# A change to a kernel

A Trainium2 kernel in raw Bass. Each change is traced through the code before it is run; then its result is given, and at the end why.

## The inputs

The reference program's inputs, by name, type and shape:

~~~text
L0_attn_x: float32 [8, 256, 128]
L0_attn_w_qkv: float32 [384, 128]
L0_attn_w_out: float32 [128, 128]
L0_ffn_router_w: float32 [128, 8]
L0_ffn_w_in: float32 [8, 128, 128]
L0_ffn_b_in: float32 [8, 128]
L0_ffn_w_out: float32 [8, 128, 128]
L0_ffn_b_out: float32 [8, 128]
~~~

## The kernel

This version passes the check below. Parts that the changes do not touch are left out, as marked.

~~~python
import concourse.bass as bass
from concourse import mybir
from contextlib import ExitStack
F32 = mybir.dt.float32
F32R = mybir.dt.float32r
BF16 = mybir.dt.bfloat16
ALU = mybir.AluOpType
ACT = mybir.ActivationFunctionType
X_AXIS = mybir.AxisListType.X
P = 128
B = 8
T = 256
E = 128
H = 16
D = E // H
NX = 8
PARTS = 3
BLK = PARTS * D
ROWS = PARTS * BLK
GB = 32
KROWS = ROWS + PARTS
QUADS = H // 4
HALF = H // 2
TILES = B * T // P
CH = 512
CT = CH // P
NCH = B * T // CH
VW = 32
SCALE = 1.0 / float(D) ** 0.5
EPS = 1e-5
GATES_AFTER = 5
LOAD_WARM_UP = 7
WARM_UP = 34
MASKED = -(2.0 ** 100)
HEAD = 1
class Batch:
    def __init__(self, pair, parity):
        self.pair, self.parity = pair, parity
    def plus(self, k):
        t = self.parity + k
        return Batch(self.pair + t // 2, t % 2)
    def times(self, per, more=0):
        return self.pair * (2 * per) + (per * self.parity + more)
def wait_apart(engine, semaphore, value, passed):
    engine.wait_ge(semaphore, value)
    engine.sem_inc(passed, 1)
def attention_moe(nc, x_t, x, wqkv_t, wout_t, router_w, w_in, b_in_t, w_out, b_out, out):
    q_scratch = nc.dram_tensor("q_scratch", [2 * PARTS * E, T], BF16, kind="Internal").ap()
    k_scratch = nc.dram_tensor("k_scratch", [2 * (2 * PARTS - 1) * E, T], BF16, kind="Internal").ap()
    with ExitStack() as ctx:
        def sb(name, shape, dt=F32):
            return ctx.enter_context(nc.sbuf_tensor(name, shape, dt))
        def sem(name):
            return ctx.enter_context(nc.semaphore(name))
        bank = [ctx.enter_context(nc.psum_tensor(f"bank{i}", [P, 512], F32)) for i in range(8)]
        score_bank, st_bank, o_bank = bank[0:3], bank[3:5], bank[5]
        misc = bank[6:8]
        hid_bank = [bank[2], bank[0]]
        y_bank = [bank[1], bank[3], bank[4], bank[5]]
        gate_bank, bias_bank = bank[6], bank[7]
        ident = sb("ident", [P, P])
        ident_bf = sb("ident_bf", [P, P], BF16)
        mask_first = sb("mask_first", [P, P], BF16)
        mask_second = sb("mask_second", [P, 2, 64], BF16)
        idle_rows = sb("idle_rows", [P, CH], BF16)
        half_power = sb("half_power", [P, CT])
        wqkv_sb = sb("wqkv_sb", [P, 3 * E])
        wout_sb = sb("wout_sb", [P, E])
        router_sb = sb("router_sb", [P, NX])
        b_in_sb = sb("b_in_sb", [P, NX])
        b_out_rows = sb("b_out_rows", [PARTS * GB, E])
        b_out_rest = sb("b_out_rest", [PARTS * GB, E])
        b_out_part = sb("b_out_part", [PARTS * GB, E], BF16)
        b_out_stack = sb("b_out_stack", [PARTS * GB, E], BF16)
        w_in_sb = sb("w_in_sb", [P, NX, P])
        w_in_hi = sb("w_in_hi", [P, NX, P], F32R)
        w_in_lo = sb("w_in_lo", [P, NX, P], F32R)
        w_out_sb = sb("w_out_sb", [P, NX, E])
        x_t_sb = sb("x_t_sb", [P, B * T])
        xt_sb = [sb(f"x_cols{i}", [P, T]) for i in range(2)]
        x_sb = [sb(f"x_rows{i}", [P, 2, E]) for i in range(2)]
        parts = [sb(f"parts{i}", [P, PARTS, 2, T], BF16) for i in range(2)]
        rest = sb("rest", [P, 2, T])
        qs = [[sb(f"qs{i}{h}", [P, HALF, T], BF16) for h in range(2)] for i in range(2)]
        ks = [[sb(f"ks{i}{h}", [P, HALF, T], BF16) for h in range(2)] for i in range(2)]
        v_sb = [sb(f"v{i}", [P, 2, H, VW]) for i in range(2)]
        neg_max = sb("neg_max", [P, 2, H])
        max_rest = sb("max_rest", [P, 2, HALF])
        max_parts = sb("max_parts", [P, 2, PARTS, HALF], BF16)
        max_t = [sb(f"max_t{h}", [PARTS * HALF, T], BF16) for h in range(2)]
        probs = [sb(f"probs{g}", [P, 3, 4, P]) for g in range(QUADS)]
        o_t = sb("o_t", [P, 2, T])
        inv_sum = sb("inv_sum", [P, 2, H])
        attn = sb("attn", [P, 2, E])
        attn_t = sb("attn_t", [P, T])
        resid = sb("resid", [P, 2, E])
        stats = sb("stats", [P, 2, 6])
        moments = sb("moments", [P, 2, 2])
        var_eps = sb("var_eps", [P, 2])
        rstd = sb("rstd", [P, 2])
        x1 = sb("x1_rows", [P, TILES, E])
        x1_pair = sb("x1_pair", [P, 2, E])
        x1_t = sb("x1_t", [P, T])
        x1_hi = sb("x1_hi", [P, B * T], F32R)
        x1_lo = sb("x1_lo", [P, B * T], F32R)
        logits = sb("logits", [P, TILES, NX])
        route = [sb(f"route{i}", [P, TILES, NX]) for i in range(6)]
        row_stat = [sb(f"row_stat{i}", [P, TILES]) for i in range(6)]
        rank_w = sb("rank_w", [P, TILES, NX])
        gate = sb("gate", [P, TILES, NX])
        gate_c = sb("gate_c", [P, CT, NX])
        gate_next = sb("gate_next", [P, CT, NX])
        gate_rest = sb("gate_rest", [P, CT, NX])
        gate_parts = sb("gate_parts", [P, CT, PARTS, GB], BF16)
        gate_t = sb("gate_t", [PARTS * GB, CH], BF16)
        hid = [sb(f"hid{i}", [P, CH]) for i in range(2)]
        stats2 = sb("stats2", [P, CT, 6])
        moments2 = sb("moments2", [P, CT, 2])
        var2 = sb("var2", [P, CT])
        rstd2 = sb("rstd2", [P, CT])
        shift2 = sb("shift2", [P, CT])
        y_sb = sb("y_sb", [P, CT, E])
        qkv_w_loaded, out_w_loaded, moe_w_loaded = sem("qkv_w_loaded"), sem("out_w_loaded"), sem("moe_w_loaded")
        x_t_loaded = [sem(f"x_t_loaded{i}") for i in range(3)]
        xt_loaded = [sem(f"xt_loaded{i}") for i in range(2)]
        x_loaded = [sem(f"x_loaded{i}") for i in range(2)]
        consts_ready = sem("consts_ready")
        sp_passed, pool_passed, dve_passed = sem("sp_passed"), sem("pool_passed"), sem("dve_passed")
        idle_zeroed = sem("idle_zeroed")
        base_ready, ones_ready = sem("base_ready"), sem("ones_ready")
        v_zeroed, v_ones = sem("v_zeroed"), sem("v_ones")
        maxima, x1_kept = sem("maxima"), sem("x1_kept")
        qk_projected, v_projected = sem("qk_projected"), sem("v_projected")
        part_top, part_rest, part_mid, part_low = sem("part_top"), sem("part_rest"), sem("part_mid"), sem("part_low")
        scratch_written = [sem(f"scratch_written{i}") for i in range(2)]
        stacked = [[sem(f"stacked{i}{h}") for h in range(2)] for i in range(2)]
        v_padded = sem("v_padded")
        scores_ready = sem("scores_ready")
        max_top, max_rested, max_mid, max_split = sem("max_top"), sem("max_rested"), sem("max_mid"), sem("max_split")
        max_turned, max_copied = sem("max_turned"), sem("max_copied")
        max_stacked = [[sem(f"max_stacked{i}{h}") for h in range(2)] for i in range(2)]
        st_ready, exp_done, masked, pv_done = sem("st_ready"), sem("exp_done"), sem("masked"), sem("pv_done")
        o_copied, o_turned, sums_inverted, normed = sem("o_copied"), sem("o_turned"), sem("sums_inverted"), sem("normed")
        attn_turned, attn_copied, projected = sem("attn_turned"), sem("attn_copied"), sem("projected")
        resid_done, stats_done, moments_done = sem("resid_done"), sem("stats_done"), sem("moments_done")
        eps_added, rstd_done, x1_done = sem("eps_added"), sem("rstd_done"), sem("x1_done")
        x1_turned, x1_copied, x1_hi_done, x1_lo_done = sem("x1_turned"), sem("x1_copied"), sem("x1_hi_done"), sem("x1_lo_done")
        logits_ready, logits_copied = sem("logits_ready"), sem("logits_copied")
        w_hi_done, w_lo_done = sem("w_hi_done"), sem("w_lo_done")
        routing, route_shifted, route_exp, gate_done = sem("routing"), sem("route_shifted"), sem("route_exp"), sem("gate_done")
        rank_ready = sem("rank_ready")
        b_out_loaded = sem("b_out_loaded")
# ... lines 153 to 160 left out
        FULL = dict(proj=True, score=True, prob=True, tail=True, turn=True, pv_last=True)
        STEPS_BEFORE = [
            (0, dict(FULL, proj=False, prob=False, tail=False, turn=False, pv_last=False)),
            (1, dict(FULL, tail=False, turn=False, pv_last=False)),
            (2, dict(FULL, turn=False)),
        ]
        LOOP_STEPS = (3, 7)
        STEPS_AFTER = [
            (7, dict(FULL, proj=False)),
            (8, dict(FULL, proj=False, score=False)),
        ]
        LAST = Batch(B // 2 - 1, 1)
        LAST_BUT_1 = Batch(B // 2 - 1, 0)
        EARLY, LATE = slice(0, TILES // 2), slice(TILES // 2, TILES)
        def st_banks(spare):
            return st_bank + score_bank[0:2] if spare else st_bank
        def all_steps(engine, step):
            for s, on in STEPS_BEFORE:
                step(Batch(s // 2, s % 2), on, s)
            with engine.Fori(LOOP_STEPS[0] // 2, LOOP_STEPS[1] // 2) as pair:
                step(Batch(pair, 1), FULL, None)
                step(Batch(pair, 1).plus(1), FULL, None)
            for s, on in STEPS_AFTER:
                step(Batch(s // 2, s % 2), on, s)
        @block.sync
        def _(sp):
            def load_xt(b):
                sp.dma_start(xt_sb[b.parity][:, :], x_t[:, bass.ds(b.times(T), T)]).then_inc(xt_loaded[b.parity], 16)
            def load_x(b):
                sp.dma_start(x_sb[b.parity][:, :, :],
                             x[bass.ds(b.times(T), T), :].rearrange("(n p) e -> p n e", p=P)) \
                    .then_inc(x_loaded[b.parity], 16)
            def write_parts(b):
                par = b.parity
                q0, k0 = par * PARTS * E, par * (2 * PARTS - 1) * E
                sp.wait_ge(part_low, b.times(1, 1))
                sp.dma_start(q_scratch[q0:q0 + PARTS * E, :].rearrange("(a r) t -> r a t", a=PARTS),
                             parts[par][:, :, 0, :]).then_inc(scratch_written[par], 16)
                sp.dma_start(k_scratch[k0:k0 + PARTS * E, :].rearrange("(a r) t -> r a t", a=PARTS),
                             parts[par][:, :, 1, :]).then_inc(scratch_written[par], 16)
                sp.dma_start(k_scratch[k0 + PARTS * E:k0 + (2 * PARTS - 1) * E, :]
                             .rearrange("(a r) t -> r a t", a=PARTS - 1),
                             parts[par][:, 0:PARTS - 1, 1, :]).then_inc(scratch_written[par], 16)
            def stack(b, h, in_use):
                par = b.parity
                if h == 0:
                    wait_apart(sp, scratch_written[par], b.pair * 48 + 48, sp_passed)
                if in_use:
                    sp.wait_ge(st_ready, b.plus(-2).times(H, HALF * (h + 1)))
                for scratch, operand, copies, step_r in ((q_scratch, qs, PARTS, 0), (k_scratch, ks, 2 * PARTS - 1, D * H * T)):
                    at = par * copies * E * T + h * HALF * T
                    sp.dma_start(operand[par][h][0:ROWS, :, :],
                                 bass.AP(scratch.tensor, scratch.offset + at, [[step_r, PARTS], [H * T, BLK], [1, HALF * T]])) \
                        .then_inc(stacked[par][h], 16)
            b0, b1 = Batch(0, 0), Batch(0, 1)
            def stack_max(b, h):
                sp.wait_ge(max_copied, b.times(2, h + 1))
                sp.dma_start(qs[b.parity][h][ROWS:KROWS, :, :], max_t[h][:, :]).then_inc(max_stacked[b.parity][h], 16)
            sp.dma_start(wqkv_sb[:, :], wqkv_t).then_inc(qkv_w_loaded, 16)
            sp.dma_start(x_t_sb[:, 0:T], x_t[:, 0:T]).then_inc(x_t_loaded[0], 16)
            sp.dma_start(x_t_sb[:, T:2 * T], x_t[:, T:2 * T]).then_inc(x_t_loaded[1], 16)
# ... lines 222 to 229 left out
            sp.wait_ge(b_out_zeroed, 1)
            for i in range(PARTS):
                sp.dma_start(b_out_rows[i * GB:i * GB + PARTS * NX, :],
                             bass.AP(b_out.tensor, b_out.offset, [[0, PARTS], [E, NX], [1, E]])).then_inc(b_out_loaded, 16)
            sp.wait_ge(ones_ready, 2)
            write_parts(b0)
            stack(b0, 0, False)
            write_parts(b1)
            stack(b0, 1, False)
            sp.wait_ge(ones_ready, 4)
            stack(b1, 0, False)
            stack(b1, 1, False)
            def step(s, on, n):
                if n == 1:
                    sp.dma_start(w_in_sb[:, :, :], w_in.rearrange("e d h -> d e h")).then_inc(moe_w_loaded, 16)
                    sp.dma_start(w_out_sb[:, :, :], w_out.rearrange("e h d -> h e d")).then_inc(moe_w_loaded, 16)
                if n == B:
                    stack_max(s.plus(-1), 1)
                if on["proj"]:
                    write_parts(s.plus(1))
                if n is None or 3 <= n <= B:
                    wait_apart(sp, resid_done, s.plus(-3).times(1, 1), sp_passed)
                    load_x(s.plus(-1))
                if on["proj"]:
                    wait_apart(sp, v_projected, s.plus(-1).times(1, 1), sp_passed)
                    load_xt(s.plus(1))
                    stack(s.plus(1), 0, True)
                if on["score"]:
                    stack_max(s, 0)
                if on["proj"]:
                    stack(s.plus(1), 1, True)
            all_steps(sp, step)
            with sp.Fori(0, NCH) as c:
                for half in range(2):
                    wait_apart(sp, y_normed, c * CT + (2 * half + 2), sp_passed)
                    sp.dma_start(out[bass.ds(c * CH + half * (CH // 2), CH // 2), :].rearrange("(n p) e -> p n e", p=P),
                                 y_sb[:, 2 * half:2 * half + 2, :]).then_inc(stored[half], 16)
            for half in range(2):
                sp.wait_ge(stored[half], NCH * 16)
        @block.gpsimd
        def _(pool):
            pool.sem_inc(x1_kept, HEAD)
            pool.memset(b_out_rows[:, :], 0.0).then_inc(b_out_zeroed, 1)
            pool.memset(ident[:, :], 0.0).then_inc(base_ready, 1)
            pool.memset(ident_bf[:, :], 0.0).then_inc(base_ready, 1)
            pool.memset(mask_first[:, :], 0.0).then_inc(base_ready, 1)
            pool.memset(mask_second[:, :, :], 0.0).then_inc(base_ready, 1)
            pool.memset(half_power[:, :], -0.5).then_inc(base_ready, 1)
            pool.wait_ge(base_ready, 5)
            for m in (ident, ident_bf):
                pool.affine_select(out=m[:, :], in_=m[:, :], compare_op=ALU.not_equal, fill=1.0, base=0,
                                   pattern=[[-1, P]], channel_multiplier=1).then_inc(consts_ready, 1)
            pool.affine_select(out=mask_first[:, :], in_=mask_first[:, :], compare_op=ALU.is_ge, fill=MASKED, base=0,
                               pattern=[[-1, P]], channel_multiplier=1).then_inc(consts_ready, 1)
            for lo in (0, 64):
                pool.wait_ge(consts_ready, 3 + lo // 32)
                part = mask_second[lo:lo + 64, 0, :]
                pool.affine_select(out=part, in_=part, compare_op=ALU.is_gt, fill=MASKED, base=0,
                                   pattern=[[1, 64]], channel_multiplier=-1).then_inc(consts_ready, 1)
                part = mask_second[lo:lo + 64, 1, :]
                pool.affine_select(out=part, in_=part, compare_op=ALU.is_ge, fill=MASKED, base=0,
                                   pattern=[[-1, 64]], channel_multiplier=1).then_inc(consts_ready, 1)
            pool.wait_ge(consts_ready, 7)
            for par in range(2):
                pool.memset(v_sb[par][:, :, :, :], 0.0).then_inc(v_zeroed, 1)
            pool.wait_ge(v_zeroed, 2)
            for par in range(2):
                for kt in range(2):
                    for s in range(2):
                        ones = v_sb[par][:, kt, :, :].rearrange("p (t s j) c -> p t s j c", t=2, s=2)[:, :, s, :, (D + 1) * s + D]
                        pool.memset(ones, 1.0).then_inc(v_ones, 1)
            for e in range(NX):
                pool.memset(rank_w[:, :, e:e + 1], float(NX - e)).then_inc(rank_ready, 1)
            pool.memset(gate_parts[:, :, :, :], 0.0).then_inc(gate_pad, 1)
            def stack_b_out():
                pool.wait_ge(b_out_loaded, 16 * PARTS)
                pool.tensor_copy(b_out_part[:, :], b_out_rows[:, :]).then_inc(b_out_steps, 1)
                pool.wait_ge(b_out_steps, 1)
                pool.tensor_tensor(b_out_rest[:, :], b_out_rows[:, :], b_out_part[:, :], ALU.subtract).then_inc(b_out_steps, 1)
                pool.tensor_copy(b_out_stack[0:GB, :], b_out_rows[0:GB, :]).then_inc(b_out_steps, 1)
                pool.wait_ge(b_out_steps, 3)
                pool.tensor_copy(b_out_part[:, :], b_out_rest[:, :]).then_inc(b_out_steps, 1)
                pool.wait_ge(b_out_steps, 4)
                pool.tensor_copy(b_out_stack[GB:2 * GB, :], b_out_rest[GB:2 * GB, :]).then_inc(b_out_steps, 1)
                pool.wait_ge(b_out_steps, 5)
                pool.tensor_tensor(b_out_stack[2 * GB:3 * GB, :], b_out_rest[2 * GB:3 * GB, :], b_out_part[2 * GB:3 * GB, :],
                                   ALU.subtract).then_inc(b_out_steps, 1)
                pool.wait_ge(b_out_steps, 6)
            def split_gates(c, halves_done):
                def block(a):
                    return gate_parts[:, :, :, a * NX:(a + 1) * NX]
                def thrice(ap):
                    return ap.unsqueeze(2).to_broadcast([P, CT, PARTS, NX])
                pool.wait_ge(gate_done, halves_done)
                if not isinstance(c, int) or c > 0:
                    wait_apart(pool, gate_turned, c, pool_passed)
                pool.tensor_copy(gate_next[:, :, :], gate[:, bass.ds(c * CT, CT), :]).then_inc(gate_split, 1)
                wait_apart(pool, gate_split, c * 5 + 1, pool_passed)
                pool.tensor_copy(block(0), thrice(gate_next[:, :, :])).then_inc(gate_split, 1)
                pool.wait_ge(gate_split, c * 5 + 2)
                pool.tensor_tensor(gate_rest[:, :, :], gate_next[:, :, :], gate_parts[:, :, 0, 0:NX], ALU.subtract).then_inc(gate_split, 1)
                wait_apart(pool, gate_split, c * 5 + 3, pool_passed)
                pool.tensor_copy(block(1), thrice(gate_rest[:, :, :])).then_inc(gate_split, 1)
                pool.wait_ge(gate_split, c * 5 + 4)
                pool.tensor_tensor(block(2), thrice(gate_rest[:, :, :]), block(1), ALU.subtract).then_inc(gate_split, 1)
            def first_deviation(b):
                wait_apart(pool, moments_done, b.times(2, 2), pool_passed)
                pool.tensor_scalar(var_eps[:, :], moments[:, :, 1], EPS, None, ALU.add).then_inc(eps_added, 1)
                pool.wait_ge(eps_added, b.times(1, 1))
                pool.tensor_tensor(rstd[:, :], var_eps[:, :], half_power[:, 0:2], ALU.pow).then_inc(rstd_done, 1)
            def keep_x1(b):
                pool.wait_ge(x1_done, b.times(2, 2))
                pool.tensor_copy(x1[:, bass.ds(b.times(2), 2), :], x1_pair[:, :, :]).then_inc(x1_kept, 1)
            def step(s, on, n):
                if on["turn"]:
                    first_deviation(s.plus(-3))
                for g in range(QUADS):
                    if on["prob"]:
                        b = s.plus(-1)
                        wait_apart(pool, exp_done, b.times(H, 4 * g + 4), pool_passed)
                        own, other = probs[g][:, 0:3:2, :, :], probs[g][:, 1, :, :]
                        pool.affine_select(out=own, in_=own, compare_op=ALU.is_ge,
                                           fill=0.0, base=0, pattern=[[0, 2], [0, 4], [1, P]],
                                           channel_multiplier=-1).then_inc(masked, 1)
                        pool.affine_select(out=other, in_=other, compare_op=ALU.is_gt,
                                           fill=0.0, base=0, pattern=[[0, 4], [-1, P]],
                                           channel_multiplier=1).then_inc(masked, 1)
                    if g == 1 and on["turn"]:
                        keep_x1(s.plus(-3))
            stack_b_out()
            all_steps(pool, step)
            first_deviation(LAST_BUT_1)
            keep_x1(LAST_BUT_1)
            pool.wait_ge(gate_pad, 1)
            split_gates(0, 1)
            first_deviation(LAST)
            keep_x1(LAST)
            def second_deviation(c):
                for half in range(2):
                    two = slice(2 * half, 2 * half + 2)
                    wait_apart(pool, moments2_done, c * CT + (2 * half + 2), pool_passed)
                    pool.tensor_scalar(var2[:, two], moments2[:, two, 1], EPS, None, ALU.add).then_inc(eps2_added, 1)
                    pool.wait_ge(eps2_added, c * 2 + (half + 1))
                    pool.tensor_tensor(rstd2[:, two], var2[:, two], half_power[:, two], ALU.pow).then_inc(rstd2_done, 1)
            split_gates(1, 1)
            second_deviation(0)
            with pool.Fori(1, NCH - 1) as c:
                split_gates(c + 1, 2)
                second_deviation(c)
            second_deviation(NCH - 1)
        @block.scalar
        def _(act):
            def exponentials(b, g, i, in_use, spare):
                k = 4 * g + i
                if i == 0 and in_use:
                    act.wait_ge(pv_done, b.plus(-1).times(QUADS, g + 1))
                act.wait_ge(st_ready, b.times(H, k + 1))
                nc.scalar.activation(probs[g][:, :, i, :], st_banks(spare)[k % len(st_banks(spare))][:, 0:3 * P].rearrange("p (k c) -> p k c", k=3), ACT.Exp, scale=SCALE) \
                    .then_inc(exp_done, 1)
            def copy_max(b, h, in_use):
                act.wait_ge(max_turned, b.times(2, h + 1))
                if in_use:
                    act.wait_ge(max_stacked[b.plus(-1).parity][h], b.plus(-1).pair * 16 + 16)
                nc.scalar.activation(max_t[h][:, :], misc[0][0:PARTS * HALF, :].bitcast(BF16)[:, 0:T], ACT.Copy).then_inc(max_copied, 1)
            def copy_output(b, in_use):
                act.wait_ge(pv_done, b.times(QUADS, QUADS))
                if in_use:
                    act.wait_ge(o_turned, b.plus(-1).times(1, 1))
                nc.scalar.activation(o_t[:, :, :], o_bank[:, :].rearrange("p (t q) -> p t q", t=2), ACT.Copy).then_inc(o_copied, 1)
            def copy_attention(b, in_use):
                act.wait_ge(attn_turned, b.times(1, 1))
                if in_use:
                    act.wait_ge(projected, b.plus(-1).times(1, 1))
                nc.scalar.activation(attn_t[:, :], misc[0][:, 0:T], ACT.Copy).then_inc(attn_copied, 1)
            def copy_x1(b, in_use):
                act.wait_ge(x1_turned, b.times(1, HEAD + 1))
                if in_use:
                    act.wait_ge(x1_lo_done, b.times(1, HEAD))
                    act.wait_ge(logits_ready, b.times(1, HEAD))
                nc.scalar.activation(x1_t[:, :], misc[1][:, 0:T], ACT.Copy).then_inc(x1_copied, 1)
            def copy_logits(b):
                act.wait_ge(logits_ready, b.times(1, HEAD + 1))
                nc.scalar.activation(logits[:, bass.ds(b.times(2), 2), :],
                                     misc[1][:, 0:2 * NX].rearrange("p (n e) -> p n e", n=2), ACT.Copy).then_inc(logits_copied, 1)
            def route_exponentials(tiles, k):
                act.wait_ge(route_shifted, k)
                nc.scalar.activation(route[1][:, tiles, :], route[0][:, tiles, :], ACT.Exp).then_inc(route_exp, 1)
            def stack_second_max(b):
                act.wait_ge(max_copied, b.times(2, 2))
                act.dma_start(qs[b.parity][1][ROWS:KROWS, :, :], max_t[1][:, :]).then_inc(max_stacked[b.parity][1], 16)
            def step(s, on, n):
                if n == B:
                    copy_max(s.plus(-1), 1, True)
                for g in range(QUADS):
                    for i in range(4):
                        if on["prob"]:
                            exponentials(s.plus(-1), g, i, n is None or n >= 2, n == B)
                        if (g, i) == (0, 1) and on["proj"]:
                            take_top(s.plus(1), n is None or n >= 1)
                        if (g, i) == (1, 0) and on["prob"] and on["score"]:
                            copy_max(s.plus(-1), 1, n is None or n >= 2)
                        if (g, i) == (1, 1) and on["prob"] and on["score"]:
                            stack_second_max(s.plus(-1))
                        if (g, i) == (1, 1) and on["score"]:
                            pad_v(s, n is None or n >= 2)
                        if (g, i) == (3, 1) and on["tail"]:
                            copy_attention(s.plus(-2), n is None or n >= 3)
# ... lines 437 to 444 left out
                    if g == 1 and n == B:
                        route_exponentials(EARLY, 1)
            def take_top(b, in_use):
                act.wait_ge(qk_projected, b.times(1, 1))
                if in_use:
                    act.wait_ge(scratch_written[b.parity], b.plus(-2).pair * 48 + 48)
                nc.scalar.activation(parts[b.parity][:, 0, :, :], misc[0][:, :].rearrange("p (a t) -> p a t", a=2), ACT.Copy).then_inc(part_top, 1)
            def pad_v(b, in_use):
                act.wait_ge(v_projected, b.times(1, 1))
                if in_use:
                    act.wait_ge(pv_done, b.plus(-2).times(QUADS, QUADS))
                else:
                    act.wait_ge(v_ones, 8)
                for kt in range(2):
                    for s in range(2):
                        dst = v_sb[b.parity][:, kt, :, (D + 1) * s:(D + 1) * s + D].rearrange("p (t s j) c -> p t s j c", t=2, s=2)[:, :, s, :, :]
                        src = misc[1][:, kt * E:(kt + 1) * E].rearrange("p (t s j c) -> p t s j c", t=2, s=2, j=4)[:, :, s, :, :]
                        nc.scalar.activation(dst, src, ACT.Copy).then_inc(v_padded, 1)
# ... lines 463 to 466 left out
            def gelu(c, e, first):
                act.wait_ge(hid_ready, c * NX + (e + 1))
                if e >= 2 or not first:
                    act.wait_ge(y_ready, c * NX + (e - 1))
                nc.scalar.activation(hid[e % 2][:, :], hid_bank[e % 2][:, :], ACT.Gelu_apprx_tanh,
                                     bias=b_in_sb[:, e:e + 1]).then_inc(gelu_done, 1)
                if e == GATES_AFTER:
                    act.wait_ge(gate_turned, c + 1)
                    nc.scalar.activation(gate_t[:, :], gate_bank[0:PARTS * GB, :].bitcast(BF16)[:, 0:CH], ACT.Copy).then_inc(gate_copied, 1)
            def second_norm(c, n, first=False):
                if n not in range(CT):
                    return
                if n == 0:
                    act.wait_ge(shift2_ready, c)
                if n % 2 == 0 and not first:
                    act.wait_ge(stored[n // 2], (c - 1) * 16)
                rows = x1[:, bass.ds((c - 1) * CT + n, 1), :].rearrange("p n e -> p (n e)")
                nc.scalar.activation(y_sb[:, n, :], rows, ACT.Identity, bias=shift2[:, n:n + 1], scale=rstd2[:, n:n + 1]).then_inc(y_normed, 1)
# ... lines 485 to 507 left out
        def _(dve):
            links = 0
            def link(ins, meanwhile=None):
                nonlocal links
                links += 1
                ins.then_inc(routing, 1)
                if meanwhile:
                    meanwhile()
                dve.wait_ge(routing, links)
            def route_shift(tiles, last, k):
                wide = row_stat[0][:, tiles].unsqueeze(2).to_broadcast([P, TILES // 2, NX])
                dve.wait_ge(logits_copied, last.times(1, HEAD + 1))
                link(nc.vector.tensor_reduce(row_stat[0][:, tiles], logits[:, tiles, :], X_AXIS, ALU.max))
                nc.vector.tensor_tensor(route[0][:, tiles, :], logits[:, tiles, :], wide, ALU.subtract).then_inc(route_shifted, 1)
            def choose(tiles, k, meanwhile=None):
                def wide(ap):
                    return ap[:, tiles].unsqueeze(2).to_broadcast([P, TILES // 2, NX])
                def first_largest(p, one_hot):
                    r4 = route[4][:, tiles, :]
                    link(nc.vector.tensor_reduce(row_stat[3][:, tiles], p, X_AXIS, ALU.max), meanwhile)
                    link(nc.vector.tensor_tensor(r4, p, wide(row_stat[3]), ALU.is_equal), meanwhile)
                    link(nc.vector.tensor_tensor(r4, r4, rank_w[:, tiles, :], ALU.mult), meanwhile)
                    link(nc.vector.tensor_reduce(row_stat[4][:, tiles], r4, X_AXIS, ALU.max), meanwhile)
                    link(nc.vector.tensor_tensor(one_hot, r4, wide(row_stat[4]), ALU.is_equal), meanwhile)
# ... lines 532 to 542 left out
                dve.wait_ge(gate_done, k)
            def split_rest(b, in_use=True):
                p = parts[b.parity]
                dve.wait_ge(part_top, b.times(1, 1))
                if in_use:
                    dve.wait_ge(part_low, b.times(1))
                nc.vector.tensor_tensor(rest[:, :, :], misc[0][:, :].rearrange("p (a t) -> p a t", a=2), p[:, 0, :, :],
                                        ALU.subtract).then_inc(part_rest, 1)
                dve.wait_ge(part_rest, b.times(1, 1))
                nc.vector.tensor_copy(p[:, 1, :, :], rest[:, :, :]).then_inc(part_mid, 1)
                dve.wait_ge(part_mid, b.times(1, 1))
                nc.vector.tensor_tensor(p[:, 2, :, :], rest[:, :, :], p[:, 1, :, :], ALU.subtract).then_inc(part_low, 1)
            def split_max(b, h, in_use):
                full = neg_max[:, :, h * HALF:(h + 1) * HALF]
                k = b.times(2, h + 1)
# ... lines 558 to 561 left out
                dve.wait_ge(max_top, k)
                nc.vector.tensor_tensor(max_rest[:, :, :], full, max_parts[:, :, 0, :], ALU.subtract).then_inc(max_rested, 1)
                dve.wait_ge(max_rested, k)
                nc.vector.tensor_copy(max_parts[:, :, 1, :], max_rest[:, :, :]).then_inc(max_mid, 1)
                dve.wait_ge(max_mid, k)
                nc.vector.tensor_tensor(max_parts[:, :, 2, :], max_rest[:, :, :], max_parts[:, :, 1, :], ALU.subtract).then_inc(max_split, 1)
            def normalise(b):
                turned = misc[1][:, :].rearrange("p (n t j c) -> p n t j c", n=2, t=2, j=4)
# ... lines 570 to 580 left out
            def first_residual(b):
                dve.wait_ge(projected, b.times(1, 1))
                dve.wait_ge(x_loaded[b.parity], b.pair * 16 + 16)
                nc.vector.tensor_tensor(resid[:, :, :], misc[1][:, 0:T].rearrange("p (n e) -> p n e", n=2),
                                        x_sb[b.parity][:, :, :], ALU.add).then_inc(resid_done, 1)
            def first_stats(b):
                dve.wait_ge(resid_done, b.times(1, 1))
                for n in range(2):
                    nc.vector.bn_stats(stats[:, n, :], resid[:, n, :]).then_inc(stats_done, 1)
            def first_moments(b):
                wait_apart(dve, stats_done, b.times(2, 2), dve_passed)
                for n in range(2):
                    nc.vector.bn_aggr(moments[:, n, :], stats[:, n, :]).then_inc(moments_done, 1)
            def first_norm(b, in_use):
                dve.wait_ge(rstd_done, b.times(1, 1))
                if in_use:
                    dve.wait_ge(x1_kept, b.times(1, HEAD))
                    dve.wait_ge(x1_turned, b.times(1, HEAD))
                for n in range(2):
                    nc.vector.tensor_scalar(x1_pair[:, n, :], resid[:, n, :], moments[:, n, 0:1], rstd[:, n:n + 1],
                                            ALU.subtract, ALU.mult).then_inc(x1_done, 1)
            def split_x1(b):
                cols = bass.ds(b.times(T), T)
                dve.wait_ge(x1_copied, b.times(1, 1))
                nc.vector.tensor_copy(x1_hi[:, cols], x1_t[:, :]).then_inc(x1_hi_done, 1)
                dve.wait_ge(x1_hi_done, b.times(1, 1))
                nc.vector.tensor_tensor(x1_lo[:, cols], x1_t[:, :], x1_hi[:, cols].bitcast(F32), ALU.subtract).then_inc(x1_lo_done, 1)
            def max_first_tile(s, g):
                dve.wait_ge(scores_ready, s.times(3 * QUADS, 3 * g + 1))
                nc.vector.tensor_reduce(neg_max[:, 0, 4 * g:4 * g + 4], score_bank[0][:, :].rearrange("p (h c) -> p h c", h=4),
                                        X_AXIS, ALU.max, negate=True).then_inc(maxima, 1)
            def max_second_tile(s, g, u):
                dve.wait_ge(scores_ready, s.times(3 * QUADS, 3 * g + 2 + u))
                nc.vector.tensor_reduce(neg_max[:, 1, 4 * g + 2 * u:4 * g + 2 * u + 2],
                                        score_bank[1 + u][:, 0:384].rearrange("p (h c) -> p h c", h=2),
                                        X_AXIS, ALU.max, negate=True).then_inc(maxima, 1)
            def step(s, on, n):
# ... lines 618 to 648 left out
                if n == 1:
                    dve.wait_ge(moe_w_loaded, 16 * 4)
                    nc.vector.tensor_copy(w_in_hi[:, :, :], w_in_sb[:, :, :]).then_inc(w_hi_done, 1)
                    dve.wait_ge(w_hi_done, 1)
                    nc.vector.tensor_tensor(w_in_lo[:, :, :], w_in_sb[:, :, :], w_in_hi[:, :, :].bitcast(F32), ALU.subtract).then_inc(w_lo_done, 1)
            dve.sem_inc(x1_lo_done, HEAD)
            nc.vector.memset(idle_rows[:, :], 0.0).then_inc(idle_zeroed, 1)
            def ones_below(par):
                for h in range(2):
                    nc.vector.memset(ks[par][h][64:P, :, :], 1.0).then_inc(ones_ready, 1)
# ... lines 659 to 663 left out
            def stage_gates(c):
                nc.vector.tensor_copy(gate_c[:, :, :], gate[:, bass.ds(c * CT, CT), :]).then_inc(gate_staged, 1)
                dve.wait_ge(gate_staged, c + 1)
            def token_rows(c, n):
                return x1[:, bass.ds(c * CT + n, 1), :].rearrange("p n e -> p (n e)")
            def gate_of(c, n, e):
                return gate_c[:, n, e:e + 1]
            def add_share(c, e, n):
                nc.vector.scalar_tensor_tensor(token_rows(c, n), y_bank[e % 4][:, n * E:(n + 1) * E], gate_of(c, n, e),
                                               token_rows(c, n), ALU.mult, ALU.add).then_inc(y_added, 1)
            def add_tile(c, e, n):
                if n == 0:
                    dve.wait_ge(y_ready, c * NX + (e + 1))
                if e == NX - 2:
                    if n == 0:
                        dve.wait_ge(bias_added, c + 1)
                elif e:
                    dve.wait_ge(y_added, c * (NX * CT) + ((e - 1) * CT + n + 1))
                add_share(c, e, n)
            def add_expert(c, e):
                for n in range(CT):
                    add_tile(c, e, n)
            def add_last_expert(c):
                dve.wait_ge(y_ready, c * NX + NX)
                for n in range(3):
                    dve.wait_ge(y_added, c * (NX * CT) + ((NX - 2) * CT + n + 1))
                    add_share(c, NX - 1, n)
                second_stats(c, 0)
                dve.wait_ge(y_added, c * (NX * CT) + (NX - 1) * CT)
                add_share(c, NX - 1, 3)
                second_moments(c, 0)
                second_stats(c, 1)
                second_moments(c, 1)
            def add_bias(c):
                dve.wait_ge(bias_ready, c + 1)
                dve.wait_ge(y_added, c * (NX * CT) + (NX - 2) * CT)
                rows = x1[:, bass.ds(c * CT, CT), :]
                nc.vector.tensor_tensor(rows, bias_bank[:, :].rearrange("p (n e) -> p n e", n=CT), rows, ALU.add).then_inc(bias_added, 1)
            def second_stats(c, half):
                wait_apart(dve, y_added, c * (NX * CT) + ((NX - 1) * CT + 2 * half + 2), dve_passed)
                for n in (2 * half, 2 * half + 1):
                    nc.vector.bn_stats(stats2[:, n, :], token_rows(c, n)).then_inc(stats2_done, 1)
            def second_moments(c, half):
                wait_apart(dve, stats2_done, c * CT + 2 * half + 2, dve_passed)
                for n in (2 * half, 2 * half + 1):
                    nc.vector.bn_aggr(moments2[:, n, :], stats2[:, n, :]).then_inc(moments2_done, 1)
            def second_norm(c, half):
                dve.wait_ge(rstd2_done, c * 2 + (half + 1))
                dve.wait_ge(stored[half], c * 16)
                for n in (2 * half, 2 * half + 1):
                    nc.vector.tensor_scalar(y_sb[:, n, :], token_rows(c, n), moments2[:, n, 0:1], rstd2[:, n:n + 1],
                                            ALU.subtract, ALU.mult).then_inc(y_normed, 1)
            first_residual(LAST_BUT_1)
            first_stats(LAST_BUT_1)
# ... lines 718 to 736 left out
            add_last_expert(0)
            def chunk(c, routing=False):
                stage_gates(c)
                add_expert(c, 0)
# ... lines 741 to 744 left out
                    choose(LATE, 2, lambda: add_tile(c, *next(shares)))
                for e, n in shares:
                    add_tile(c, e, n)
                add_bias(c)
                add_expert(c, NX - 2)
                wait_apart(dve, y_normed, c * CT, dve_passed)
                add_last_expert(c)
            def second_shift(c):
                dve.wait_ge(rstd2_done, c * 2 + 2)
                nc.vector.scalar_tensor_tensor(shift2[:, :], moments2[:, :, 0], -1.0, rstd2[:, :], ALU.mult, ALU.mult).then_inc(shift2_ready, 1)
            chunk(1, routing=True)
            dve.wait_ge(x1_kept, HEAD + B)
            with dve.Fori(2, NCH) as c:
                chunk(c)
            second_norm(NCH - 1, 0)
            second_norm(NCH - 1, 1)
        @block.tensor
        def _(pe):
            mm = nc.tensor.matmul
            def project_qk(b):
                for a in range(2):
                    last = mm(misc[0][:, a * T:(a + 1) * T], wqkv_sb[:, a * E:(a + 1) * E], x_t_sb[:, bass.ds(b.times(T), T)], start=True, stop=True)
                last.then_inc(qk_projected, 1)
            def project_v(b):
                pe.wait_ge(xt_loaded[b.parity], b.pair * 16 + 16)
                for kt in range(2):
                    last = mm(misc[1][:, kt * E:(kt + 1) * E], xt_sb[b.parity][:, kt * P:(kt + 1) * P], wqkv_sb[:, 2 * E:3 * E], start=True, stop=True)
                last.then_inc(v_projected, 1)
            def scores_first_tile(b, g, in_use):
                q, k = qs[b.parity][g // 2], ks[b.parity][g // 2]
                if g % 2 == 0:
                    pe.wait_ge(stacked[b.parity][g // 2], b.pair * 32 + 32)
                if in_use:
                    pe.wait_ge(maxima, b.times(3 * QUADS, 3 * g - 2))
                mm(score_bank[0][:, :], ident_bf[:, :], mask_first[:, :].unsqueeze(1).to_broadcast([P, 4, P]), start=True, stop=True)
                for i in range(4):
                    h = 4 * (g % 2) + i
                    last = mm(score_bank[0][:, i * P:(i + 1) * P], q[0:ROWS, h, 0:P], k[0:ROWS, h, 0:P], start=False, stop=True, skip_group_check=True)
                last.then_inc(scores_ready, 1)
            def scores_second_tile(b, g, u, in_use):
                q, k = qs[b.parity][g // 2], ks[b.parity][g // 2]
                bank_u = score_bank[1 + u]
                if in_use:
                    pe.wait_ge(maxima, b.times(3 * QUADS, 3 * g - (1 - u)))
                edges = bank_u[:, 0:384].rearrange("p (h a c) -> p h a c", h=2, a=3)[:, :, 0:3:2, :]
                mm(edges, ident_bf[:, :], mask_second[:, :, :].unsqueeze(1).to_broadcast([P, 2, 2, 64]), start=True, stop=True)
                for i in range(2):
                    h = 4 * (g % 2) + 2 * u + i
                    for half in range(2):
                        lo = 64 * half
                        last = mm(bank_u[lo:lo + 64, i * 192:(i + 1) * 192], q[0:ROWS, h, P + lo:P + lo + 64], k[0:ROWS, h, lo:lo + 192],
                                  start=False, stop=True, skip_group_check=True)
                last.then_inc(scores_ready, 1)
            def turned_scores(b, g, i, started, spare=False):
                q, k = qs[b.parity][g // 2], ks[b.parity][g // 2]
                if g % 2 == 0 and i == 0:
                    pe.wait_ge(max_stacked[b.parity][g // 2], b.pair * 16 + 16)
                n, h = 4 * g + i, 4 * (g % 2) + i
                if spare and n >= 4:
                    pe.wait_ge(exp_done, b.times(H, n - 3))
                elif spare and n >= 2:
                    pe.wait_ge(maxima, b.times(3 * QUADS, 3 * QUADS))
                elif started or n >= 2:
                    pe.wait_ge(exp_done, b.times(H, n - 1))
                out_bank = st_banks(spare)[n % len(st_banks(spare))]
                mm(out_bank[:, 0:T], k[0:KROWS, h, 0:P], q[0:KROWS, h, :], start=True, stop=True)
                mm(out_bank[:, T:T + P], k[0:KROWS, h, P:T], q[0:KROWS, h, P:T], start=True, stop=True).then_inc(st_ready, 1)
            def weigh_values(b, g):
                t, s = g // 2, g % 2
                pe.wait_ge(masked, b.times(2 * QUADS, 2 * g + 2))
                if g == 0:
                    pe.wait_ge(v_padded, b.times(4, 4))
                for kt in range(2):
                    for j in range(4):
                        h = 4 * g + j
                        v = v_sb[b.parity][:, kt, h, :]
                        rows = slice(VW * j, VW * (j + 1))
                        if kt == 0:
                            last = mm(o_bank[rows, t * T:(t + 1) * T], v, probs[g][:, 0:2, j, :], start=s == 0, stop=s == 1, skip_group_check=True)
                        else:
                            last = mm(o_bank[rows, t * T + P:(t + 1) * T], v, probs[g][:, 2, j, :], start=False, stop=s == 1, skip_group_check=True)
                last.then_inc(pv_done, 1)
            def turn_max(b, h):
                turned = misc[0][0:PARTS * HALF, :].bitcast(BF16)
                pe.wait_ge(max_split, b.times(2, h + 1))
                for n in range(2):
                    last = nc.tensor.transpose(turned[:, n * P:(n + 1) * P], max_parts[:, n, :, :].rearrange("p a h -> p (a h)"), ident_bf[:, :])
                last.then_inc(max_turned, 1)
            def turn_output(b):
                pe.wait_ge(o_copied, b.times(1, 1))
                for n in range(2):
                    for t in range(2):
                        last = nc.tensor.transpose(misc[1][:, (2 * n + t) * P:(2 * n + t + 1) * P], o_t[:, t, n * P:(n + 1) * P], ident[:, :])
                last.then_inc(o_turned, 1)
            def turn_attention(b):
                pe.wait_ge(normed, b.times(4, 4))
                for n in range(2):
                    last = nc.tensor.transpose(misc[0][:, n * P:(n + 1) * P], attn[:, n, :], ident[:, :])
                last.then_inc(attn_turned, 1)
            def project_out(b):
                pe.wait_ge(attn_copied, b.times(1, 1))
                for n in range(2):
                    last = mm(misc[1][:, n * E:(n + 1) * E], attn_t[:, n * P:(n + 1) * P], wout_sb[:, :], start=True, stop=True)
                last.then_inc(projected, 1)
            def turn_x1(b):
                pe.wait_ge(x1_done, b.times(2, 2))
                for n in range(2):
                    last = nc.tensor.transpose(misc[1][:, n * P:(n + 1) * P], x1_pair[:, n, :], ident[:, :])
                last.then_inc(x1_turned, 1)
            def route_logits(b):
                pe.wait_ge(x1_copied, b.times(1, 1))
                for n in range(2):
                    last = mm(misc[1][:, n * NX:(n + 1) * NX], x1_t[:, n * P:(n + 1) * P], router_sb[:, :], start=True, stop=True)
                last.then_inc(logits_ready, 1)
            def first_layer(c, e, first):
                if e >= 2 or not first:
                    pe.wait_ge(gelu_done, c * NX + (e - 1))
                elif e == 1:
                    pe.wait_ge(exp_done, B * H - 1)
                cols = bass.ds(c * CH, CH)
                for i, (w, xx) in enumerate(((w_in_lo, x1_hi), (w_in_hi, x1_lo), (w_in_hi, x1_hi))):
                    last = mm(hid_bank[e % 2][:, :], w[:, e, :], xx[:, cols], start=i == 0, stop=i == 2)
                last.then_inc(hid_ready, 1)
            def second_layer(c, e, first):
                pe.wait_ge(gelu_done, c * NX + (e + 1))
                if e >= 4 or not first:
                    pe.wait_ge(y_added, c * (NX * CT) + (e - 3) * CT)
                for n in range(CT):
                    last = mm(y_bank[e % 4][:, n * E:(n + 1) * E], hid[e % 2][:, n * P:(n + 1) * P], w_out_sb[:, e, :], start=True, stop=True)
                last.then_inc(y_ready, 1)
            def biases(c, first):
                pe.wait_ge(gate_copied, c + 1)
                if first:
                    pe.wait_ge(b_out_steps, 6)
                else:
                    pe.wait_ge(bias_added, c)
                for n in range(CT):
                    last = mm(bias_bank[:, n * E:(n + 1) * E], gate_t[:, n * P:(n + 1) * P], b_out_stack[:, :], start=True, stop=True)
                last.then_inc(bias_ready, 1)
            def unit(c, e, first):
                first_layer(c, e, first)
                if e == GATES_AFTER:
                    pe.wait_ge(gate_split, c * 5 + 5)
                    turned = gate_bank[0:PARTS * GB, :].bitcast(BF16)
                    for n in range(CT):
                        last = nc.tensor.transpose(turned[:, n * P:(n + 1) * P], gate_parts[:, n, :, :].rearrange("p a g -> p (a g)"), ident_bf[:, :])
                    last.then_inc(gate_turned, 1)
                if e == NX - 1:
                    biases(c, first)
                if e:
                    second_layer(c, e - 1, first)
            def finish(c, first, more=True):
                if more:
                    first_layer(c + 1, 0, False)
                second_layer(c, NX - 1, first)
            def keep_warm(count):
                for _ in range(count):
                    mm(o_bank[:, :], idle_rows[:, 0:P], idle_rows[:, :], start=True, stop=True)
# ... lines 903 to 905 left out
            keep_warm(LOAD_WARM_UP)
            pe.wait_ge(qkv_w_loaded, 16)
            pe.wait_ge(x_t_loaded[0], 16)
            project_qk(Batch(0, 0))
# ... lines 910 to 1043 left out
_OUT = (B, T, E)
def kernel(L0_attn_x, L0_attn_w_qkv, L0_attn_w_out, L0_ffn_router_w, L0_ffn_w_in, L0_ffn_b_in, L0_ffn_w_out, L0_ffn_b_out):
# ... lines 1046 to 1066 left out
    args = [nc.dram_tensor(name, a.shape, F32, kind="ExternalInput").ap() for name, a in arrays.items()]
    args.append(nc.dram_tensor("out", (B * T, E), F32, kind="ExternalOutput").ap())
# ... lines 1069 to 1072 left out
~~~

## The check

Each version is built for the chip and then run in the instruction-level simulator with its race detector on. The run must end, and the outputs must be finite and agree with the reference within bounds. A version can fail by a data race, a semaphore race, a deadlock, NaN or inf, wrong values, a read of memory that it has not written, or a refusal by the build. The simulator fills memory that was never written with NaN and refuses most reads of bytes that still belong to an earlier tile. The race detector takes semaphore waits and drains, with what follows from them, as order. Queue order serves between TensorE's matmuls and transposes, except in the row-tile case below; on another engine it does not order a compute instruction's write after an earlier compute instruction's read, whatever the distance. It also counts as data races, when nothing orders them, two engines on one PSUM bank and 32-partition quadrant, reads included; two matmuls from different row tiles of one tiling mode into one bank and quadrant; and two Pool instructions in which different Q7 cores both read or both write the same 16 partitions, the cores being counted from each operand's start partition. A wait on an engine's compute instruction covers its earlier compute instructions. Most reads of SBUF or PSUM bytes last written under another tensor's name are refused, padding included.

## Change 1, to the kernel above

~~~diff
--- before.py
+++ after.py
@@ -78,6 +78,10 @@
         w_out_sb = sb("w_out_sb", [P, NX, E])
         x_t_sb = sb("x_t_sb", [P, B * T])
         xt_sb = [sb(f"x_cols{i}", [P, T]) for i in range(2)]
+        xt_hi = [sb(f"x_cols_hi{i}", [P, T], F32R) for i in range(2)]
+        xt_lo = [sb(f"x_cols_lo{i}", [P, T], F32R) for i in range(2)]
+        wv_hi = sb("wv_hi", [P, E], F32R)
+        wv_lo = sb("wv_lo", [P, E], F32R)
         x_sb = [sb(f"x_rows{i}", [P, 2, E]) for i in range(2)]
         parts = [sb(f"parts{i}", [P, PARTS, 2, T], BF16) for i in range(2)]
         rest = sb("rest", [P, 2, T])
@@ -125,6 +129,7 @@
         xt_loaded = [sem(f"xt_loaded{i}") for i in range(2)]
         x_loaded = [sem(f"x_loaded{i}") for i in range(2)]
         consts_ready = sem("consts_ready")
+        wv_split, xt_hi_done, xt_split = sem("wv_split"), sem("xt_hi_done"), sem("xt_split")
         sp_passed, pool_passed, dve_passed = sem("sp_passed"), sem("pool_passed"), sem("dve_passed")
         idle_zeroed = sem("idle_zeroed")
         base_ready, ones_ready = sem("base_ready"), sem("ones_ready")
@@ -251,7 +256,7 @@
                     wait_apart(sp, resid_done, s.plus(-3).times(1, 1), sp_passed)
                     load_x(s.plus(-1))
                 if on["proj"]:
-                    wait_apart(sp, v_projected, s.plus(-1).times(1, 1), sp_passed)
+                    wait_apart(sp, xt_split, s.plus(-1).times(1, 1), sp_passed)
                     load_xt(s.plus(1))
                     stack(s.plus(1), 0, True)
                 if on["score"]:
@@ -301,6 +306,19 @@
             for e in range(NX):
                 pool.memset(rank_w[:, :, e:e + 1], float(NX - e)).then_inc(rank_ready, 1)
             pool.memset(gate_parts[:, :, :, :], 0.0).then_inc(gate_pad, 1)
+            def split_xt(b, in_use):
+                if in_use:
+                    pool.wait_ge(v_projected, b.plus(-2).times(1, 1))
+                wait_apart(pool, xt_loaded[b.parity], b.pair * 16 + 16, pool_passed)
+                pool.tensor_copy(xt_hi[b.parity][:, :], xt_sb[b.parity][:, :]).then_inc(xt_hi_done, 1)
+                pool.wait_ge(xt_hi_done, b.times(1, 1))
+                pool.tensor_tensor(xt_lo[b.parity][:, :], xt_sb[b.parity][:, :], xt_hi[b.parity][:, :].bitcast(F32),
+                                   ALU.subtract).then_inc(xt_split, 1)
+            def split_wv():
+                pool.wait_ge(qkv_w_loaded, 16)
+                pool.tensor_copy(wv_hi[:, :], wqkv_sb[:, 2 * E:3 * E]).then_inc(wv_split, 1)
+                pool.wait_ge(wv_split, 1)
+                pool.tensor_tensor(wv_lo[:, :], wqkv_sb[:, 2 * E:3 * E], wv_hi[:, :].bitcast(F32), ALU.subtract).then_inc(wv_split, 1)
             def stack_b_out():
                 pool.wait_ge(b_out_loaded, 16 * PARTS)
                 pool.tensor_copy(b_out_part[:, :], b_out_rows[:, :]).then_inc(b_out_steps, 1)
@@ -356,6 +374,10 @@
                                            channel_multiplier=1).then_inc(masked, 1)
                     if g == 1 and on["turn"]:
                         keep_x1(s.plus(-3))
+                    if g == 2 and on["proj"]:
+                        split_xt(s.plus(1), n is None or n >= 1)
+            split_wv()
+            split_xt(Batch(0, 0), False)
             stack_b_out()
             all_steps(pool, step)
             first_deviation(LAST_BUT_1)
@@ -766,9 +788,11 @@
                     last = mm(misc[0][:, a * T:(a + 1) * T], wqkv_sb[:, a * E:(a + 1) * E], x_t_sb[:, bass.ds(b.times(T), T)], start=True, stop=True)
                 last.then_inc(qk_projected, 1)
             def project_v(b):
-                pe.wait_ge(xt_loaded[b.parity], b.pair * 16 + 16)
+                pe.wait_ge(wv_split, 2)
+                pe.wait_ge(xt_split, b.times(1, 1))
                 for kt in range(2):
-                    last = mm(misc[1][:, kt * E:(kt + 1) * E], xt_sb[b.parity][:, kt * P:(kt + 1) * P], wqkv_sb[:, 2 * E:3 * E], start=True, stop=True)
+                    for i, (xx, w) in enumerate(((xt_lo, wv_hi), (xt_hi, wv_lo), (xt_hi, wv_hi))):
+                        last = mm(misc[1][:, kt * E:(kt + 1) * E], xx[b.parity][:, kt * P:(kt + 1) * P], w[:, :], start=i == 0, stop=i == 2)
                 last.then_inc(v_projected, 1)
             def scores_first_tile(b, g, in_use):
                 q, k = qs[b.parity][g // 2], ks[b.parity][g // 2]
~~~

### Trace

**Step 1. The hunks in order.**
- Tensors: `xt_hi` and `xt_lo` (two each, [P, 256] F32R), `wv_hi` and `wv_lo` ([P, 128] F32R).
- Semaphores: `wv_split`, `xt_hi_done`, `xt_split`.
- Sync `step`: the wait before `load_xt(s.plus(1))` changes from `v_projected` to `xt_split`, both at `s.plus(-1).times(1, 1)`.
- Pool: new `split_xt(b, in_use)` and `split_wv()`, reading `xt_sb` and `wqkv_sb[:, 2 * E:3 * E]`.
- Pool `step`: at `g == 2 and on["proj"]`, `split_xt(s.plus(1), ...)`. Before `stack_b_out()`: `split_wv()` and `split_xt(Batch(0, 0), False)`.
- TensorE `project_v`: the wait on `xt_loaded` becomes waits on `wv_split` (2) and `xt_split` (`b.times(1, 1)`). Six matmuls go into `misc[1]` instead of two.

**Step 2. Space.** The growth is 4 × 1024 + 2 × 512 = 5120 bytes per partition. The printed tensors come to roughly 152 KiB before it, with `probs` 24576, `qs` and `ks` 32768 together, and `x1_hi` and `x1_lo` 16384 together as the largest. The Trainium skill's SBUF page gives about 208 KiB usable on this chip, so there is ample room.

**Step 3. Operands.** Do the new Pool instructions touch PSUM? No: all operands are SBUF tensors, starting at partition 0 and spanning 128. The three-term product has the same form as `first_layer`, lo·hi, hi·lo, hi·hi, with `start=i == 0, stop=i == 2`. In `misc[1]` each output is 128 fp32 columns, so both fit in the 2 KiB bank. The group for kt 0 is complete before kt 1 starts, so the second group's `start` clears bits that no later accumulation needs. `xx[b.parity]` indexes a list and `w[:, :]` a tensor, which matches the names in the tuple.

**Step 4. The weight split.** `split_wv` waits `qkv_w_loaded` 16, which the printed DMA of `wqkv_sb` raises. The copy raises `wv_split` to 1, the wait for 1 orders the read of `wv_hi`, and the subtraction raises it to 2. TensorE waits for 2. The bytes of both halves are written under their own names before use, and nobody overwrites them.

**Step 5. Buffer reuse on `xt_sb`.** Sync now refills `xt_sb[0]` with batch 2 after `xt_split` ≥ 1. Is anything still reading the old contents? TensorE no longer reads `xt_sb`. The subtraction for batch 0 is what raises `xt_split`, and a wait on it covers the earlier copy. `stack(s.plus(1), 0, True)` carries its own `st_ready` wait, so it does not rest on the removed `v_projected` wait.

**Step 6. Pool prologue, batch 0.** `split_xt(Batch(0, 0), False)` waits `xt_loaded[0]` ≥ 16. The load of batch 0 falls in the omitted lines of the sync queue. The printed `step` loads only `s.plus(1)`, that is batch 2 and later, so batches 0 and 1 must be loaded there. The copy makes `xt_hi_done` = 1, the wait `b.times(1, 1)` = 1 passes, and the subtraction makes `xt_split` = 1.

**Step 7. Which batches does Pool split afterwards?** The call is gated by `on["proj"]`, and `all_steps` gives these values:
- n = 0: `dict(FULL, proj=False, ...)`, so there is no split. This is the step whose `s.plus(1)` is batch 1.
- n = 1: proj is True and `s.plus(1)` = `Batch(0, 1).plus(1)` = Batch(1, 0), batch 2.
- n = 2: batch 3.
- Loop, middle trip with pair = 2: `Batch(2, 1)` is step 5 and splits batch 6; step 6 splits batch 7.
- n = 7 and n = 8: proj False.

So the splits cover batches 0, 2, 3, 4, 5, 6, 7. Does any other line split batch 1? The Pool block prints `split_wv()`, `split_xt(Batch(0, 0), False)`, `stack_b_out()`, `all_steps(pool, step)`, and nothing after that calls `split_xt`. The Pool block has no omitted lines. Batch 1 is never split.

**Step 8. What the counts do with the missing trip.** At n = 1, g == 2, Pool runs `split_xt(Batch(1, 0), True)`:
- `v_projected` ≥ `Batch(0, 0).times(1, 1)` = 1, met once batch 0 is projected.
- `xt_loaded[0]` ≥ 1 · 16 + 16 = 32, met by sync's load of batch 2, which needs only `xt_split` ≥ 1.
- The copy raises `xt_hi_done` from 1 to 2.
- `pool.wait_ge(xt_hi_done, b.times(1, 1))` asks for 1 · 2 + 0 + 1 = 3.

The only incrementer of `xt_hi_done` is Pool itself, now stopped in front of every later copy. The value stays 2 and the wait is never met. The subtraction behind it never issues, so `xt_split` stays 1.

**Step 9. The consumer side.** Could another path release it? `project_v(Batch(0, 1))` waits `xt_split` ≥ 0 · 2 + 1 + 1 = 2. Its call site lies in omitted lines, but `pad_v` at score step 1 requires `v_projected` ≥ 2, so batch 1 must be projected. TensorE therefore stops as well, whether or not Pool has already reached g == 2. If TensorE's stop comes first and holds up Pool's earlier `exp_done` wait, the result is still a stop. Sync then halts too: at n = 2, before loading batch 3, it needs `xt_split` ≥ `Batch(0, 1).times(1, 1)` = 2.

**Step 10. Anything earlier than that stop?** Batch 2's copy overwrites `xt_hi[0]` after `v_projected` ≥ 1, so it follows the matmuls that read batch 0. In the prologue, Pool raises `b_out_zeroed` before its new waits, so sync's wait on it cannot cycle with `split_xt(Batch(0, 0), False)`. No unordered pair appears among the new accesses up to the halt.

**Step 11. Weighing.** The missing split of batch 1 is independent of schedule: `xt_hi_done` can reach only 2 where 3 is required, and `xt_split` can reach only 1 where 2 is required. Data races, space and operand rules show nothing ahead of it. The forecast is a run that does not end, with Pool, TensorE and sync blocked in the early steps.

Verdict before the run: it deadlocks (chance of passing: 2 in 100).

### Result

The version deadlocked.

~~~text
DeadlockException: Deadlock detected!
simulate(): machine quiescent with 36 timeline(s) still parked — deadlock:
  core 0 I-103: parked on SemWait { wait: SyncWait { sync_type: semaphore, id: 148, ant_name: Some("st_ready"), wait_mode: sem_ge_imm, wait_value: Some(8), wait_reg: None }, receive_overhead_ns: 0 }
  core 0 I-1473: parked on SemWait { wait: SyncWait { sync_type: semaphore, id: 137, ant_name: Some("scores_ready"), wait_mode: sem_ge_imm, wait_value: Some(18), wait_reg: None }, receive_overhead_ns: 7 }
  core 0 I-2670: parked on SemWait { wait: SyncWait { sync_type: semaphore, id: 113, ant_name: Some("xt_split"), wait_mode: sem_ge_imm, wait_value: Some(2), wait_reg: None }, receive_overhead_ns: 29 }
~~~

## Trying a fix

Steps 7 and 9 found it. `xt_split` 2 is `project_v(Batch(0, 1))`; `st_ready` 8 is sync's `stack` for batch 2, and `scores_ready` 18 is Vector's batch 1, both behind TensorE. A repair must split batch 1 once, between batches 0 and 2.

~~~diff
--- before.py
+++ after.py
@@ -379,4 +379,5 @@
             split_wv()
             split_xt(Batch(0, 0), False)
+            split_xt(Batch(0, 1), False)
             stack_b_out()
             all_steps(pool, step)
~~~

Batch 1 now raises `xt_hi_done` and `xt_split` to 2, so batch 2 finds its 3 and every later count fits. Its buffers are fresh, hence `False`. The new wait needs `xt_loaded[1]` at 16; that load is likely in the left-out sync lines ahead of any wait on Pool. The remaining risk is a fault in the later steps that the early stop hid, or the numerical error of the split product; reuse of `xt_hi` is guarded by `v_projected`. Chance of passing: 88 in 100.

The patched version passed the check.

The run confirms that the missing split of batch 1 was the fault, and that no later one lay hidden. It does not prove the code on a chip, where it was not run. The patch cures the fault and keeps the whole change. `stack_b_out()` now also waits for the load of batch 1, whose place in sync's queue was a guess at left-out lines. By the same counts a split in Pool's step 0 should serve too, but it was not run.

## Why change 1 failed

The rule that decides the case is that a wait no increment can meet never ends; it comes from the code and the message. Before the change `project_v` waited on `xt_loaded[b.parity]`, which each load raises by itself, so no per-batch work on Pool was needed. The Trainium skill's page on debugging hangs lists unsatisfiable semaphore waits as a cause, so a chip would hang too (not run).

The trace in hindsight. The forecast was right. Step 7 decided it, listing the splits as batches 0, 2 to 7. Its "middle trip with pair = 2" is false, since `Fori(LOOP_STEPS[0] // 2, LOOP_STEPS[1] // 2)` runs pairs 1 and 2 only and pair 2 is the last trip; the list of batches still holds. Step 9 named the TensorE wait that the message reports. Step 8 is false for this run: "The copy raises `xt_hi_done` from 1 to 2". `st_ready` never reached 8, so `exp_done` stayed under 8, Pool stopped by g = 1, and the count stayed 1; step 9's hedge about `exp_done` was the real order. Step 9's "Sync then halts too: at n = 2" is false: sync was already held at n = 1, in `stack` of batch 2. Step 8's statement that sync's load of batch 2 "needs only `xt_split` ≥ 1" is false as well: `write_parts` of batch 2, with its wait for `part_low` 3, stands before that load in sync's queue. Step 6's loads of batches 0 and 1 and step 9's call site rested on left-out lines. The pass of the patched version settles that batch 1 is loaded without waiting for Pool's later work.

To carry over. When a per-batch producer moves to another engine, list the batches it handles over the prologue, each step's flags and the loop, and compare that list with the consumer's waits, above all for the first batches.
